# A change to a kernel

A Trainium2 kernel in raw Bass. Each change is traced through the code before it is run; then its result is given, and at the end why.

## The inputs

From the reference program:

~~~python
kernel_name = 'mk_seq_postln_d1_jaxref_r8_d1e1ea'
~~~

The reference program's inputs, by name, type and shape:

~~~text
L0_attn_x: float32 [2, 1024, 256]
L0_attn_wq_w: float32 [256, 256]
L0_attn_wq_b: float32 [256]
L0_attn_wk_w: float32 [64, 256]
L0_attn_wk_b: float32 [64]
L0_attn_wv_w: float32 [64, 256]
L0_attn_wv_b: float32 [64]
L0_attn_cp_w: float32 [256, 256]
L0_attn_cp_b: float32 [256]
L0_ffn_gate_w: float32 [16, 256]
L0_ffn_gate_b: float32 [16]
L0_ffn_w1_shared: float32 [256, 176]
L0_ffn_w2_shared: float32 [176, 256]
L0_ffn_w3_shared: float32 [256, 176]
L0_ffn_w1_routed: float32 [16, 256, 176]
L0_ffn_w2_routed: float32 [16, 176, 256]
L0_ffn_w3_routed: float32 [16, 256, 176]
~~~

## The kernel

This version passes the check below. Parts that the changes do not touch are left out, as marked.

~~~python
from contextlib import ExitStack
import concourse.bass as bass
import numpy as np
from concourse import mybir
F32 = mybir.dt.float32
F32R = mybir.dt.float32r
BF16 = mybir.dt.bfloat16
U16 = mybir.dt.uint16
U32 = mybir.dt.uint32
ALU = mybir.AluOpType
ACT = mybir.ActivationFunctionType
AX_X = mybir.AxisListType.X
P = 128
B, T, C = 2, 1024, 256
NH, G = 16, 4
NKV = NH // G
HD = C // NH
KVW = NKV * HD
KC = C // P
TT = T // P
HALF = 512
NHALF = T // HALF
TH = HALF // P
NE, HID, TOPK = 16, 176, 4
HALL = (NE + 1) * HID
NCH = -(-HALL // P)
NCR = NE * HID // P
LAST = HALL - (NCH - 1) * P
EPS = 1e-5
NEG = -1e30
I32 = mybir.dt.int32
GROUPS = B * T // HALF
PROBROWS = 3 * NE
PAIRS = ((0, 0), (0, 1), (0, 2), (1, 0), (1, 1), (2, 0))
ROWS = len(PAIRS) * HD
MROWS = 2
QROWS = ROWS + MROWS
NSLOT = 3
NPROB = 3
assert NHALF * NKV == TT
NREST = 4
WLOADQ, WLOADK, WLOADS1, WLOADS2 = 2, 5, 3, 4
WARM = 9
NT = B * TT
NX = NE + 1
KA, KB, KB2 = P, HID - P, 64
REG = B * T + P
META = 3 * TOPK
ROW = C + META
NTILE = 2 * -(-(B * T * TOPK // P + NE) // 2)
NRP = NTILE // 2
NSHP = NT // 2
EARLY = 4
NFULL = ((GROUPS - 1) * HALF * TOPK - NE * (P - 1)) // P // 4 * 4
NPAIR = NRP + NSHP
LASTR = EARLY + NRP - 1
MOST = (B * T * TOPK - P) // P + NE
assert MOST == NTILE - 1
ADDER = (("pool", "pool"), ("pe", "pe"), ("dve", "pool"), ("pe", "dve"), ("pe", "pool"), ("pe", "dve"), ("pe", "pool"), ("pe", "pe"))
SUMS = [(n, t) for n in range(NSHP) for t in range(2) if ADDER[n][t] == "pe"]
FIRST_LATE = [s for s in SUMS if s[0] >= 2][0]
POOLED = [(n, t) for n in range(NSHP) for t in range(2) if ADDER[n][t] == "pool"]
UNITS = [((n, 0), (n, 1)) for n in range(NSHP - 1)] + [((NSHP - 1, t),) for t in range(2)]
POWS_AFTER = {(0, 1): (0,), (2, 1): (1, 2), (4, 1): (3, 4)}
DVE_ORDER = [("sum", 2, 0), ("stat", 0), ("stat", 1), ("shift", 0), ("sum", 3, 1), ("shift", 1), ("stat", 2), ("stat", 3), ("shift", 2),
             ("sum", 5, 1), ("stat", 4), ("shift", 3), ("shift", 4), ("stat", 5), ("stat", 6), ("shift", 5), ("stat", 7), ("shift", 6),
             ("stat", 8), ("shift", 7), ("shift", 8)]
FAR = B * T * TOPK
NXS, NYS, NSEL = 3, 2, 6
NSCAT = 8
PAD0 = 5
HEADGROUPS = [(b, q, g) for b in range(B) for q in range(NHALF) for g in range(NKV)]
NK = len(HEADGROUPS)
def max_units(q):
    if q:
        return [(i, (h,), c, HALF, c0) for i in range(TH, TT) for h in range(G) for c0, c in ((0, HALF), (HALF, (i + 1) * P - HALF))]
    units = [(0, (0, 1, 2, 3), P, P, 0)] + [(1, (h, h + 1), 2 * P, 2 * P, 0) for h in (0, 2)]
    units += [(i, (h,), (i + 1) * P, HALF, 0) for i in (2, 3) for h in range(G)]
    return units
def last_max(k):
    return ("smax", k, len(max_units(HEADGROUPS[k][1])) - 1)
def exp_steps(q):
    return [(j, max(0, P * (j - TH * q)), j >= TH * q) for j in range(TH * (q + 1))]
def first_items(b):
    weights = [("wT", 0), ("wT", 1)] if b == 0 else []
    items = [("xT", b, k, 0) for k in range(KC)] + weights + [("proj", b, 0, 0), ("proj", b, 1, 0)]
    items += [("xT", b, k, 1) for k in range(KC)] + ([("wT", 2)] if b == 0 else [])
    return items + [("v", b), ("proj", b, 2, 0)]
def later_items(b):
    return [("proj", b, m, 1) for m in range(KC + 1)] + ([("wT", 3)] if b == 0 else [])
def rows_items(b, q):
    items = []
    for s in range(TH + 3):
        for lag, name in ((0, "yT"), (1, "cp"), (2, "ln"), (3, "x1T")):
            if 0 <= s - lag < TH:
                items.append((name, b, q * TH + s - lag))
    items += [("gate", b, q), ("route", b, q), ("rank", b, q)]
    return items + ([("list", 0)] if (b, q) == (B - 1, NHALF - 2) else [])
S_KINDS = ("proj", "v", "smax", "norm", "cp", "gate", "rank", "list")
T_KINDS = ("wT", "xT", "st", "mrow", "yT", "x1T")
STEPS = [(k, n) for k, (_, q, _) in enumerate(HEADGROUPS) for n in range(len(exp_steps(q)))]
STEP_NO = {s: n for n, s in enumerate(STEPS)}
def last_exp(k):
    return ("st", k, len(exp_steps(HEADGROUPS[k][1])) - 1, G - 1)
ORDER = """
# ... lines 106 to 116 left out
    after = {("wA", 0, 3): [("evac", 0)]}
# ... lines 118 to 150 left out
LASTU = [("wU", s) for s in range(10, NX)]
def rows_steps():
    b, q = B - 1, NHALF - 1
    steps = []
    for s in range(TH + 3):
        steps.append([(name, b, q * TH + s - lag) for lag, name in ((0, "yT"), (4, "logits"), (1, "cp"), (2, "ln"), (3, "x1T"))
                      if 0 <= s - lag < TH])
    steps += [[("gate", b, q)], [("route", b, q)], [("hits", b, q)], [("shares", b, q), ("rank", b, q)],
              [("counts", 1)], [("tiles", 1)], [("list", 1)]]
    return steps
SEQ = plan()
STEPS_LATE = rows_steps()
LATE = [item for step in STEPS_LATE for item in step]
SLOTS = dict(zip([(i, second) for i in range(-2, 2) for second in range(2)] + [(2, 0), (3, 0), (3, 1), (4, 0), (5, 0), (6, 0)],
                 STEPS_LATE))
def late(i, second):
    return SLOTS.get((i, second), [])
def count(*kinds):
    return {item: n + 1 for n, item in enumerate(i for i in SEQ + LATE if i[0] in kinds)}
S_NO, T_NO = count(*S_KINDS), count(*T_KINDS)
LAST_NORM = [i for i in SEQ if i[0] == "norm"][-1]
BEFORE_LATE = {"S": sum(i[0] in S_KINDS for i in SEQ), "T": sum(i[0] in T_KINDS for i in SEQ)}
PV_NO, EVAC_NO = count("pv"), count("evac")
PROJ_NO, CP_NO, LN_NO = count("proj"), count("cp"), count("ln")
SEL_NO = {item: n + 1 for n, item in enumerate(
    i for i in SEQ if i[0] == "st" and i[3] == G - 1 and exp_steps(HEADGROUPS[i[1]][1])[i[2]][2])}
LASTCP = ("cp", B - 1, TT - 1)
UNDER = 5
LAST_AT = {-2: LASTU[0:1], -1: LASTU[1:3], 0: LASTU[3:UNDER], 1: LASTU[UNDER:]}
LOWS_AFTER = {1: LASTU[0:1], 2: LASTU[1:2], 3: LASTU[2:]}
BASE, TOP = 16512, 229344
CONSTS, MASKS = 15, 10
ONES_PAIR = 1.0019378662109375
QAT = (1, 2, 0)
BOUNDED = "counted on the chip from 16 experts and 80 tiles"
WORDER = [i[1:] for i in SEQ if i[0] == "wsplit"]
AORDER = [u for u in WORDER if u[0] != "wB"]
BORDER = [u for u in WORDER if u[0] == "wB"]
def attention_moe(nc, x, wq_w, wq_b, wk_w, wk_b, wv_w, wv_b, cp_w, cp_b, gate_w, gate_b,
                  w1_shared, w2_shared, w3_shared, w1_routed, w2_routed, w3_routed,
                  rot_q, rot_k, expert_of, iota_e, out):
    xs_dram = nc.dram_tensor("xs_scratch", (NX * REG, ROW), F32, kind="Internal").ap()
    y4_dram = nc.dram_tensor("y4_scratch", (FAR, C), F32, kind="Internal").ap()
    ctx = ExitStack()
    with ctx:
        def sem(name):
            return ctx.enter_context(nc.semaphore(name))
        def pb(name, shape, dt=F32, stack=ctx):
            return stack.enter_context(nc.psum_tensor(name, shape, dt))
        place = [BASE]
        def sb(name, shape, dt=F32):
            width = 2 if dt is BF16 else 4
            size = -(-int(np.prod(shape[1:])) * width // 32) * 32
            t = nc.alloc_sbuf_tensor_at(name, shape, dt, offset=place[0])
            place[0] += size
            assert place[0] <= TOP, name
            return t
        ident = sb("ident", [P, P])
        ident_b = sb("ident_b", [P, P], BF16)
        mask_b = sb("mask_b", [P, P], BF16)
        tri_b = sb("tri_b", [P, P], BF16)
        ones_b = sb("ones_b", [P, P], BF16)
        eps_pow = sb("eps_pow", [P, TH])
        x1row = sb("x1row", [P, NT, ROW])
        padrow = sb("padrow", [P, ROW])
        cpb_b = sb("cpb_b", [P, C])
        gwT = sb("gwT", [P, KC, NE])
# ... lines 218 to 241 left out
        EI = sb("EI", [1, NTILE], I32)
        RI = sb("RI", [1, NTILE], I32)
        BI = sb("BI", [1, NE], I32)
        MX = sb("MX", [P, 2, G, TH])
        M2 = sb("M2", [P, MROWS, G * TH], BF16)
        MT = sb("MT", [MROWS * G * TH, P], BF16)
# ... lines 248 to 252 left out
        prs = sb("prs", [P, 2, 2, TOPK])
        sel = sb("sel", [P, NSEL, 2, 2])
        dst = sb("dst", [P, NSEL, 2], U32)
        st2 = sb("st2", [P, 2, 6])
        mv2 = sb("mv2", [P, NSHP, 2, 2])
        ve2 = sb("ve2", [P, NSHP, 2])
        rs2 = sb("rs2", [P, NSHP, 2])
        sh2 = sb("sh2", [P, NSHP, 2])
        work = place[0]
# ... lines 262 to 269 left out
        x1L = sb("x1L", [P, 2, KC, P])
# ... lines 271 to 288 left out
        y4 = sb("y4", [P, NT, TOPK, C])
# ... lines 290 to 309 left out
        KS = [sb("KS0", [QROWS, NKV, T], BF16)]
        V = [sb("V0", [P, TT, NKV, 2 * HD])]
# ... lines 312 to 315 left out
        QS = sb("QS", [QROWS, NSLOT, 2 * G, HALF], BF16)
# ... lines 317 to 319 left out
        O = sb("O", [P, 2, HALF])
# ... lines 321 to 332 left out
        psR = pb("psR", [P, HALF], F32, moe)
# ... lines 334 to 336 left out
        psR2 = pb("psR2", [P, HALF], F32, moe)
# ... lines 338 to 347 left out
        s_const = sem("s_const")
# ... lines 349 to 396 left out
        s_g = sem("s_g")
# ... lines 398 to 401 left out
        s_y0 = sem("s_y0")
        s_y1 = sem("s_y1")
        s_sel = sem("s_sel")
        s_ysc = [sem(f"s_ysc{i}") for i in range(NYS)]
        s_y4a = [sem(f"s_y4a_{i}") for i in range(NSHP)]
        s_y4b = [sem(f"s_y4b_{i}") for i in range(NSHP)]
        s_sum = sem("s_sum")
        s_added = sem("s_added")
        s_shift = sem("s_shift")
        s_st2 = sem("s_st2")
        s_var2 = sem("s_var2")
        s_rstd2 = sem("s_rstd2")
        s_norm2 = sem("s_norm2")
        s_out = sem("s_out")
        block = ctx.enter_context(nc.Block())
        x1 = x1row[:, :, 0:C]
        ID, WT, DT = slice(C, C + TOPK), slice(C + TOPK, C + 2 * TOPK), slice(C + 2 * TOPK, ROW)
        def tile_of(b, i):
            return b * TT + i
        def shared(m):
            return m < EARLY or m >= EARLY + NRP
        def shared_pair(m):
            return m if m < EARLY else m - NRP
        def sum_bank(n, t):
            c = slice(0, C) if t else slice(C, 2 * C)
            if (n, t) == (NSHP - 1, 1):
                return psR[:, c]
            return (psR[:, c], psR2[:, c], psX[:, 1 - t, :, :].rearrange("p k t -> p (k t)"),
                    psG[:, 1 - t, :, :].rearrange("p k t -> p (k t)"), psH[:, 0, c], psH[:, 1, c], psY[:, 0, c], psY[:, 1, c])[n]
        def weight_part(u):
            kind = u[0]
            if kind == "wA":
                return [a[:, u[1]:u[2], n, :] for a, n in ((wA, 0), (wA, 1), (wA_raw, 1))]
            return [a[:, u[1], n, :, :] for a, n in ((wU, 0), (wU, 1), (wU_raw, 1))]
        def loads_of(u):
            return {"wA": 2 if u[1] == 0 else 1, "wB": 4 if u[1] == 0 else 2, "wU": 2}[u[0]]
        @block.sync
        def _(sp):
            def xload(b, half):
                t0 = b * T + half * HALF
                i0 = b * TT + half * TH
                sp.dma_start(x1[:, i0:i0 + TH, :],
                             x[t0:t0 + HALF, :].rearrange("(i p) c -> p i c", p=P)).then_inc(s_x[b][half], 16)
            xload(0, 0)
            sp.dma_start(bk_n[:, :], wk_b.rearrange("(p a) -> p a", a=1)).then_inc(s_wk, 16)
# ... lines 447 to 450 left out
            def keys_part(b, half, part):
                c = slice(half * HALF, (half + 1) * HALF)
                sp.wait_ge((s_part1, s_part2, s_part3)[part], PROJ_NO[("proj", b, 0, half)])
                if (part, half) == (0, 0):
                    sp.wait_ge(s_ones[b], 2)
                for a, pair in enumerate(PAIRS):
                    if pair[1] == part:
                        sp.dma_start(KS[b][a * HD:(a + 1) * HD, :, c], kp[:, part, c]).then_inc(s_kload[b][half], 16)
            def queries_part(s, part):
                b, q, g = HEADGROUPS[2 * s]
                m = g // 2
                sp.wait_ge((s_part1, s_part2, s_part3)[part], PROJ_NO[("proj", b, 1 + m, q)])
                for a, pair in enumerate(PAIRS):
                    if pair[0] == part:
                        sp.dma_start(QS[a * HD:(a + 1) * HD, QAT[s % NSLOT], :, :],
                                     qp[:, m, part, q * HALF:(q + 1) * HALF]).then_inc(s_qload[s % NSLOT], 16)
# ... lines 467 to 503 left out
            def run(item):
                kind = item[0]
                if kind == "kload":
                    _, b, half = item
                    for part in range(3):
                        keys_part(b, half, part)
                        if (b, half) == (0, 0):
                            queries_part(0, part)
                elif kind == "qload":
                    s = item[1]
                    if s >= NSLOT:
                        last = 2 * (s - NSLOT) + 1
                        sp.wait_ge(s_T, T_NO[("st", last, len(exp_steps(HEADGROUPS[last][1])) - 1, G - 1)])
                    if s:
                        for part in range(3):
                            queries_part(s, part)
                    if s == 0:
                        xload(1, 0)
                        xload(1, 1)
                    if s == 3:
                        sp.wait_ge(s_const, CONSTS)
                        sp.dma_start(xs_dram[NE * REG:NE * REG + NE * P, :].rearrange("(m p) c -> p m c", p=P),
                                     padrow[:, :].unsqueeze(1).to_broadcast([P, NE, ROW])).then_inc(s_pad, 16)
                elif kind == "mrow":
                    k = item[1]
                    sp.wait_ge(s_Tfree, T_NO[item])
                    g = HEADGROUPS[k][2]
                    sp.dma_start(QS[ROWS:QROWS, QAT[(k // 2) % NSLOT], g % 2 * G:(g % 2 + 1) * G, :]
                                 .rearrange("s h (i t) -> s (h i) t", t=P), MT[:, :]).then_inc(s_mrow, 16)
                elif kind == "wload":
                    freed(item[1:])
                    load_weights(item[1:])
# ... lines 536 to 541 left out
            def pads(e0):
                if e0 == 0:
                    sp.wait_ge(s_bi, 1)
                _, rows = nc.values_load_multi_w_load_instructions(
                    BI[0:1, e0:e0 + 2], engines=(mybir.EngineType.SP,), min_val=0, max_val=NX * REG - P,
                    skip_runtime_bounds_check_because=BOUNDED)
                for row in rows:
                    sp.dma_start(xs_dram[bass.ds(row, P), :], padrow[:, :]).then_inc(s_pad, 16)
            sp.wait_ge(s_S, S_NO[("gate", B - 1, NHALF - 2)])
            sp.wait_ge(s_wlob, len(BORDER))
            sp.wait_ge(s_Sfree, S_NO[("list", 0)])
            for h in range(GROUPS - 1):
                sp.wait_ge(s_scat[h], 16 * TH * TOPK)
            for n in range(NRP):
# ... lines 556 to 559 left out
                if 2 * n == NFULL:
                    sp.wait_ge(s_Sfree, S_NO[("list", 1)])
                    sp.wait_ge(s_scat[GROUPS - 1], 16 * TH * TOPK)
                    sp.wait_ge(s_pad, 16 * NX)
# ... lines 564 to 575 left out
            for i in range(NYS):
                sp.wait_ge(s_ysc[i], 16 * len([n for n in range(MOST) if n // 2 % NYS == i]))
            y4_rows = y4_dram.rearrange("(i p k) c -> p i (k c)", p=P, k=TOPK)
            for n in range(NSHP):
                for i, s in ((2 * n, s_y4a[n]), (2 * n + 1, s_y4b[n])):
                    sp.dma_start(y4[:, i, :, :].rearrange("p k c -> p (k c)"), y4_rows[:, i, :]).then_inc(s, 16)
            for n in range(NSHP):
                sp.wait_ge(s_norm2, 2 * (n + 1))
                sp.dma_start(out[2 * n * P:2 * (n + 1) * P, :].rearrange("(i p) c -> p i c", p=P),
                             x1[:, 2 * n:2 * n + 2, :]).then_inc(s_out, 16)
            sp.wait_ge(s_out, 16 * NSHP)
        @block.gpsimd
        def _(pool):
            chain = [0]
            def link(ins):
                chain[0] += 1
                ins.then_inc(s_pool, 1)
                pool.wait_ge(s_pool, chain[0])
            for m in (ident, ident_b, mask_b, padrow):
                nc.gpsimd.memset(m[:, :], 0.0).then_inc(s_const, 1)
            for m in (tri_b, ones_b):
                nc.gpsimd.memset(m[:, :], 1.0).then_inc(s_const, 1)
            pool.wait_ge(s_const, 6)
            for m in (ident, ident_b):
                nc.gpsimd.affine_select(out=m[:, :], in_=m[:, :], compare_op=ALU.not_equal, fill=1.0, base=0,
                                        pattern=[[-1, P]], channel_multiplier=1).then_inc(s_const, 1)
            nc.gpsimd.affine_select(out=mask_b[:, :], in_=mask_b[:, :], compare_op=ALU.is_ge, fill=NEG, base=0,
                                    pattern=[[-1, P]], channel_multiplier=1).then_inc(s_const, 1)
            nc.gpsimd.affine_select(out=tri_b[:, :], in_=tri_b[:, :], compare_op=ALU.is_ge, fill=0.0, base=-1,
                                    pattern=[[1, P]], channel_multiplier=-1).then_inc(s_const, 1)
            nc.gpsimd.memset(eps_pow[:, :], -0.5).then_inc(s_const, 1)
            nc.gpsimd.memset(padrow[:, ID], -1.0).then_inc(s_const, 1)
            pool.dma_start(cp_n[:, :, :], cp_w.rearrange("(m p) c -> p m c", p=P)).then_inc(s_wload2, 16)
            pool.dma_start(cpb_b[:, :], cp_b.partition_broadcast(P)).then_inc(s_wload2, 16)
            pool.dma_start(gb_b[:, :], gate_b.partition_broadcast(P)).then_inc(s_wload2, 16)
            pool.dma_start(iota_b[:, :], iota_e.partition_broadcast(P)).then_inc(s_wload2, 16)
            nc.gpsimd.iota(x1row[:, :, DT], pattern=[[P * TOPK, NT], [1, TOPK]], base=-FAR, channel_multiplier=TOPK,
                           allow_small_or_imprecise_dtypes=True).then_inc(s_const, 1)
            nc.gpsimd.iota(jcol[:, :], pattern=[[0, 1]], base=0, channel_multiplier=1,
                           allow_small_or_imprecise_dtypes=True).then_inc(s_const, 1)
            nc.gpsimd.iota(j128[:, :], pattern=[[0, 1]], base=0, channel_multiplier=P,
                           allow_small_or_imprecise_dtypes=True).then_inc(s_const, 1)
            nc.gpsimd.memset(KS[1][:, :, :].bitcast(F32), ONES_PAIR).then_inc(s_ones[1], 1)
            nc.gpsimd.memset(V[1][:, :, :, HD:2 * HD], 1.0).then_inc(s_ones[1], 1)
            def scatter_rows(b, q, n):
                h = b * NHALF + q
                i, k = divmod(n, TOPK)
                if n == 0:
                    pool.wait_ge(s_slot, h + 1)
                    pool.wait_ge(s_const, CONSTS)
                nc.gpsimd.indirect_dma_start(
                    xs_dram, bass.IndirectOffsetOnAxis(ap=slotu[:, h, i, k:k + 1], axis=0),
                    x1row[:, tile_of(b, q * TH + i), :], None, bounds_check=NX * REG - 1,
                    oob_is_err=False).then_inc(s_scat[h], 16)
            def run(item):
                kind = item[0]
                if kind == "split":
                    _, b, m, half = item
                    n = PROJ_NO[("proj", b, m, half)] - 1
                    rows = KVW if m == 0 else P
                    part = (kp if m == 0 else qp[:, m - 1, :, :])[:, :, half * HALF:(half + 1) * HALF]
                    pool.wait_ge(s_part2, n + 1)
                    nc.gpsimd.tensor_tensor(part[:, 2, :], rest[0:rows, n % NREST, :], part[:, 1, :], ALU.subtract).then_inc(s_part3, 1)
                elif kind == "norm":
                    b, i = divmod(item[1], NHALF * NKV)
                    if item[1] == 0:
                        pool.wait_ge(s_wload2, 16 * WLOADS2)
                    if i == 0:
                        pool.wait_ge(s_T, T_NO[("xT", b, KC - 1, NHALF - 1)])
                    row = x1[:, tile_of(b, i), :]
                    nc.gpsimd.tensor_tensor(row, row, cpb_b[:, :], ALU.add).then_inc(s_res, 1)
                elif item in SEL_NO:
                    _, k, n, _ = item
                    pool.wait_ge(s_Tfree, T_NO[item])
                    blk = prob[:, (PV_NO[("pv", k, n)] - 1) % NPROB, :, 0:P]
                    nc.gpsimd.affine_select(out=blk, in_=blk, compare_op=ALU.is_ge, fill=0.0, base=0,
                                            pattern=[[0, G], [1, P]], channel_multiplier=-1).then_inc(s_diag, 1)
                elif kind == "cp":
                    n = CP_NO[item] - 1
                    pool.wait_ge(s_var, n + 1)
                    nc.gpsimd.tensor_tensor(rs1[:, n % 3, :], ve1[:, n % 3, :], eps_pow[:, 0:1], ALU.pow).then_inc(s_rs1, 1)
                    pool.wait_ge(s_rs1, n + 1)
                    nc.gpsimd.tensor_scalar(sh1[:, n % 3, :], mv1[:, n % 3, 0:1], rs1[:, n % 3, 0:1], -1.0,
                                            ALU.mult, ALU.mult).then_inc(s_rstd, 1)
                elif kind == "wzero":
                    pool.wait_ge(s_part3, len(PROJ_NO))
                    pool.wait_ge(s_Sfree, max(S_NO[("v", B - 1)], S_NO[("proj", B - 1, KC, 1)]))
                    nc.gpsimd.memset(wB_raw[:, :, :], 0.0).then_inc(s_wzero, 1)
                elif kind == "wsplit":
                    u = item[1:]
                    if u[0] == "wB":
                        return
                    pool.wait_ge(s_whi, WORDER.index(u) + 1)
                    hi, lo, raw = weight_part(u)
                    nc.gpsimd.tensor_tensor(lo, raw, hi.bitcast(F32), ALU.subtract).then_inc(s_wlo, 1)
                elif kind == "scat":
                    scatter_rows(*item[1:])
            for item in SEQ:
                run(item)
            pool.wait_ge(s_pv, len(PV_NO))
            nc.gpsimd.memset(w_[:, :, :], 0.0).then_inc(s_gzero, 1)
            for n in range(TH):
                run(("cp", B - 1, TT - TH + n))
                for u in LOWS_AFTER.get(n, ()):
                    pool.wait_ge(s_whi2, LASTU.index(u) + 1)
                    hi, lo, raw = weight_part(u)
                    nc.gpsimd.tensor_tensor(lo, raw, hi.bitcast(F32), ALU.subtract).then_inc(s_wlo2, 1)
            def send(n):
                pool.wait_ge(s_sel, n + 1)
                for t, s in enumerate((s_y0, s_y1)):
                    if 2 * n + t == MOST:
                        return
                    pool.wait_ge(s, EARLY + n + 1)
                    nc.gpsimd.indirect_dma_start(
                        y4_dram, bass.IndirectOffsetOnAxis(ap=dst[:, n % NSEL, t:t + 1], axis=0),
                        ys[:, n % NYS, t, :], None, bounds_check=FAR - 1, oob_is_err=False).then_inc(s_ysc[n % NYS], 16)
            for n in range(NSCAT):
                scatter_rows(B - 1, NHALF - 1, n)
            for n in range(NRP):
                send(n)
                if NSCAT + n < TH * TOPK:
                    scatter_rows(B - 1, NHALF - 1, NSCAT + n)
            def token_rows(n, t):
                i = 2 * n + t
                pool.wait_ge((s_y4a, s_y4b)[t][n], 16)
                link(nc.gpsimd.tensor_tensor(y4[:, i, 0:2, :], y4[:, i, 0:2, :], y4[:, i, 2:4, :], ALU.add))
                link(nc.gpsimd.tensor_tensor(y4[:, i, 0, :], y4[:, i, 0, :], y4[:, i, 1, :], ALU.add))
                if n >= EARLY:
                    pool.wait_ge((s_y0, s_y1)[t], n + NRP + 1)
                nc.gpsimd.tensor_tensor(x1[:, i, :], x1[:, i, :], y4[:, i, 0, :], ALU.add).then_inc(s_added, 1)
            def rstd(u):
                n, t0 = UNITS[u][0]
                c = slice(t0, t0 + len(UNITS[u]))
                pool.wait_ge(s_var2, u + 1)
                nc.gpsimd.tensor_tensor(rs2[:, n, c], ve2[:, n, c], eps_pow[:, 0:len(UNITS[u])], ALU.pow).then_inc(s_rstd2, 1)
            for n, t in POOLED:
                token_rows(n, t)
                for before in POWS_AFTER.get((n, t), ()):
                    rstd(before)
            for u in range(5, len(UNITS)):
                rstd(u)
        @block.scalar
        def _(act):
            for m in range(KC):
# ... lines 720 to 724 left out
            def run(item):
# ... lines 726 to 728 left out
                if kind == "st":
# ... lines 730 to 732 left out
                    if h == 0 and step >= NPROB:
                        act.wait_ge(s_pv, step - NPROB + 1)
                    act.wait_ge(s_T, T_NO[item])
                    nc.scalar.activation(prob[:, step % NPROB, h, 0:HALF - c0], ps[:, 0:HALF - c0], ACT.Exp).then_inc(s_Tfree, 1)
                elif kind == "evac":
                    k = item[1]
# ... lines 739 to 829 left out
            def split_rows(m):
                act.wait_ge(s_xT, m + 1)
                if m >= 2:
                    act.wait_ge(s_up, m - 1)
                nc.scalar.copy(xh[:, m % 2, :, :, :], psX[:, :, :, :]).then_inc(s_xh, 1)
            def first_hidden(m):
                if m:
                    act.wait_ge(s_z, m)
                    act.wait_ge(s_tanh, m)
                act.wait_ge(s_up, m + 1)
                nc.scalar.copy(h1[:, :, :], psH[:, :, 0:HID]).then_inc(s_h1, 1)
            def tanh(m):
                if m:
                    act.wait_ge(s_g, m)
                if shared(m):
                    act.wait_ge(s_h1, m + 1)
                    src = h1
                else:
                    act.wait_ge(s_z, m + 1)
                    src = z
                nc.scalar.activation(t_[:, :, :], src[:, :, :], ACT.Tanh, scale=0.5).then_inc(s_tanh, 1)
            def split_gated(m):
                act.wait_ge(s_gT, m + 1)
                if m >= 2:
                    act.wait_ge(s_down, m - 1)
                nc.scalar.copy(gh[:, m % 2, :, :, :], psG[:, :, :, :]).then_inc(s_gh, 1)
            def scaled(m):
                if shared(m):
                    return
                n = m - EARLY
                act.wait_ge(s_down, m + 1)
                act.wait_ge(s_sel, n + 1)
                if n >= NYS:
                    act.wait_ge(s_ysc[n % NYS], 32 * (n // NYS))
                for t, done in enumerate((s_y0, s_y1)):
                    nc.scalar.activation(ys[:, n % NYS, t, :], psY[:, t, 0:C], ACT.Identity,
                                         scale=sel[:, n % NSEL, t, 0:1]).then_inc(done, 1)
# ... lines 867 to 885 left out
                    act.wait_ge(s_w[u], 32)
                    hi, lo, raw = weight_part(u)
                    nc.scalar.copy(hi, raw).then_inc(s_whi2, 1)
            for u, unit in enumerate(UNITS):
                act.wait_ge(s_shift, u + 1)
                for n, t in unit:
                    row = x1[:, 2 * n + t, :]
                    nc.scalar.activation(row, sum_bank(n, t) if (n, t) in SUMS else row, ACT.Identity, scale=rs2[:, n, t:t + 1],
                                         bias=sh2[:, n, t:t + 1]).then_inc(s_norm2, 1)
        @block.vector
        def _(dve):
            chain = [0]
            def link(ins):
                chain[0] += 1
                ins.then_inc(s_dve, 1)
                dve.wait_ge(s_dve, chain[0])
# ... lines 902 to 905 left out
            def route_hits(tiles):
                idf = x1row[:, tiles, ID]
                link(nc.vector.tensor_tensor(
                    hit[:, :, :, :], iota_b[:, :].unsqueeze(1).unsqueeze(1).to_broadcast([P, TH, TOPK, NE]),
                    idf.unsqueeze(3).to_broadcast([P, TH, TOPK, NE]), ALU.is_equal))
                with nc.allow_low_precision("0 or 1 and their sums below 2, exact in bf16"):
                    nc.vector.tensor_reduce(out=pick[:, :, :], in_=hit[:, :, :, :].rearrange("p i k e -> p i e k"),
                                            op=ALU.add, axis=AX_X).then_inc(s_pick, 1)
            def route_shares(tiles):
                link(nc.vector.tensor_reduce(out=tsum[:, :, 0], in_=top[:, :, 0:TOPK], op=ALU.add, axis=AX_X))
                link(nc.vector.reciprocal(trec[:, :, :], tsum[:, :, :]))
                nc.vector.scalar_tensor_tensor(out=x1row[:, tiles, WT], in0=top[:, :, 0:TOPK], scalar=0.5,
                                               in1=trec[:, :, :].to_broadcast([P, TH, TOPK]), op0=ALU.mult, op1=ALU.mult)
# ... lines 919 to 1083 left out
            def low_rows(m):
                dve.wait_ge(s_xh, m + 1)
                nc.vector.tensor_tensor(xl[:, m % 2, :, :, :], psX[:, :, :, :], xh[:, m % 2, :, :, :].bitcast(F32),
                                        ALU.subtract).then_inc(s_xl, 1)
            def product(m):
                dve.wait_ge(s_h1, m + 1)
                if m:
                    dve.wait_ge(s_g, m)
                nc.vector.tensor_tensor(z[:, :, :], h1[:, :, :], psH[:, :, HID:2 * HID], ALU.mult).then_inc(s_z, 1)
            def gated(m):
                dve.wait_ge(s_tanh, m + 1)
                dve.wait_ge(s_z, m + 1)
                if m:
                    dve.wait_ge(s_gT, m)
                else:
                    dve.wait_ge(s_gzero, 1)
                nc.vector.scalar_tensor_tensor(out=w_[:, :, 0:HID], in0=t_[:, :, :], scalar=1.0, in1=z[:, :, :],
                                               op0=ALU.add, op1=ALU.mult)
                nc.vector.scalar_tensor_tensor(out=w_[:, :, KA + KB2:KA + KB2 + KB], in0=t_[:, :, KA:HID], scalar=1.0,
                                               in1=z[:, :, KA:HID], op0=ALU.add, op1=ALU.mult).then_inc(s_g, 1)
            def low_gated(m):
                dve.wait_ge(s_gh, m + 1)
                nc.vector.tensor_tensor(gl[:, m % 2, :, :, :], psG[:, :, :, :], gh[:, m % 2, :, :, :].bitcast(F32),
                                        ALU.subtract).then_inc(s_gl, 1)
            def match(n):
                j = n % NSEL
                dve.wait_ge(s_xs[n % NXS], 32 * (n // NXS + 1))
                if n >= NSEL:
                    dve.wait_ge(s_y0, EARLY + n - NSEL + 1)
                    dve.wait_ge(s_y1, EARLY + n - NSEL + 1)
                    dve.wait_ge(s_ysc[n % NYS], 32 * ((n - NSEL) // NYS + 1))
                for t in range(2):
# ... lines 1116 to 1121 left out
                link(nc.vector.tensor_reduce(out=sel[:, j, :, :], in_=prs[:, :, :, :], op=ALU.add, axis=AX_X))
                nc.vector.tensor_scalar(dst[:, j, :], sel[:, j, :, 1], float(FAR), None, ALU.add).then_inc(s_sel, 1)
            def scaled(m):
                if not shared(m):
                    return
                dve.wait_ge(s_down, m + 1)
                n = shared_pair(m)
                if n == 0 or n >= EARLY:
                    for h in range(GROUPS - 1 if n == 0 else GROUPS):
                        dve.wait_ge(s_scat[h], 16 * TH * TOPK)
                for t, s in enumerate((s_y0, s_y1)):
                    row = x1[:, 2 * n + t, :]
                    nc.vector.scalar_tensor_tensor(out=row, in0=psY[:, t, 0:C], scalar=0.5, in1=row,
                                                   op0=ALU.mult, op1=ALU.add).then_inc(s, 1)
            for i in range(-2, NPAIR + 2):
                if 0 <= i < NPAIR:
                    gated(i)
                if i - 2 >= 0 and i - 2 != LASTR:
                    scaled(i - 2)
                if i + 2 < NPAIR:
                    low_rows(i + 2)
                    if not shared(i + 2):
                        if 2 * (i + 2 - EARLY) in (0, NFULL):
                            dve.wait_ge(s_Sfree, S_NO[("list", int(i + 2 > EARLY))])
                        match(i + 2 - EARLY)
                if 0 <= i + 1 < NPAIR:
# ... lines 1148 to 1153 left out
                    run(item)
                if i - 1 == LASTR:
                    scaled(LASTR)
            def token_rows(n, t):
                i = 2 * n + t
                row = x1[:, i, :]
                dve.wait_ge((s_y4a, s_y4b)[t][n], 16)
                link(nc.vector.tensor_tensor(y4[:, i, 0:2, :], y4[:, i, 0:2, :], y4[:, i, 2:4, :], ALU.add))
                link(nc.vector.tensor_tensor(y4[:, i, 0, :], y4[:, i, 0, :], y4[:, i, 1, :], ALU.add))
                link(nc.vector.tensor_tensor(row, row, y4[:, i, 0, :], ALU.add))
            def statistics(u):
                for n, t in UNITS[u]:
                    row = x1[:, 2 * n + t, :]
                    if ADDER[n][t] == "pe":
                        dve.wait_ge(s_sum, max(SUMS.index(u_) for u_ in SUMS if u_[0] == n and (n < NSHP - 1 or u_ == (n, t))) + 1)
                        row = sum_bank(n, t)
                    elif ADDER[n][t] == "pool":
                        dve.wait_ge(s_added, POOLED.index((n, t)) + 1)
                    last = nc.vector.bn_stats(st2[:, t, :], row)
                link(last)
                for n, t in UNITS[u]:
                    last = nc.vector.bn_aggr(mv2[:, n, t, :], st2[:, t, :])
                link(last)
                n, t0 = UNITS[u][0]
                c = slice(t0, t0 + len(UNITS[u]))
                nc.vector.tensor_scalar(ve2[:, n, c], mv2[:, n, c, 1], EPS, None, ALU.add).then_inc(s_var2, 1)
            def shifts(u):
                n, t0 = UNITS[u][0]
                c = slice(t0, t0 + len(UNITS[u]))
                dve.wait_ge(s_rstd2, u + 1)
                nc.vector.scalar_tensor_tensor(out=sh2[:, n, c], in0=mv2[:, n, c, 0], scalar=-1.0, in1=rs2[:, n, c],
                                               op0=ALU.mult, op1=ALU.mult).then_inc(s_shift, 1)
            dve.wait_ge(s_y0, NPAIR)
            dve.wait_ge(s_y1, NPAIR)
            for step in DVE_ORDER:
                if step[0] == "sum":
                    token_rows(step[1], step[2])
                elif step[0] == "stat":
# ... lines 1192 to 1195 left out
        def _(pe):
            mm = nc.tensor.matmul
            pe.wait_ge(s_const, 6)
            for n in range(WARM):
                mm(psS[:, 0, :], ones_b[:, :], ones_b[:, :].unsqueeze(1).to_broadcast([P, HALF // P, P]), start=True, stop=True)
            pe.wait_ge(s_const, MASKS)
            def late_logits(i):
                for k in range(KC):
                    last = mm(psR[:, C + i * NE:C + (i + 1) * NE], x1L[:, i % 2, k, :], gwT[:, k, :],
                              start=(k == 0), stop=(k == KC - 1))
                return last
# ... lines 1207 to 1379 left out
            def keep_warm(count):
                for n in range(count):
                    mm(psG[:, :, :, :].rearrange("p t n k -> p (t n k)"), ones_b[:, :],
                       ones_b[:, :].unsqueeze(1).to_broadcast([P, HALF // P, P]), start=True, stop=True)
# ... lines 1384 to 1392 left out
            def tiles_of(m):
                return range(1 if m == LASTR else 2)
            def rows_back(m):
                if m:
                    pe.wait_ge(s_xl, m)
                if shared(m):
                    pe.wait_ge(s_x1, NT if m >= EARLY else 2 * EARLY)
                    n = shared_pair(m)
                    src = x1row[:, 2 * n:2 * n + 2, :]
                else:
                    n = m - EARLY
                    pe.wait_ge(s_xs[n % NXS], 32 * (n // NXS + 1))
                    src = xs[:, n % NXS, :, :]
                for t in tiles_of(m):
                    for k in range(KC):
                        last = nc.tensor.transpose(psX[:, t, k, :], src[:, t, k * P:(k + 1) * P], ident[:, :])
                last.then_inc(s_xT, 1)
            def expert(m, t):
                return slice(0, 1) if shared(m) else bass.ds(experts[m][t], 1)
# ... lines 1412 to 1438 left out
            def gated_back(m):
                pe.wait_ge(s_g, m + 1)
                if m:
                    pe.wait_ge(s_gl, m)
                for t in tiles_of(m):
                    for n in range(2):
                        last = nc.tensor.transpose(psG[:, t, n, :], w_[:, t, n * P:(n + 1) * P], ident[:, :])
                last.then_inc(s_gT, 1)
            def down(m):
                pe.wait_ge(s_gl, m + 1)
                if m:
                    pe.wait_ge(s_y0, m)
                    if m != LASTR:
                        pe.wait_ge(s_y1, m)
                for t in tiles_of(m):
                    e = expert(m, t)
                    j = m % 2
                    mm(psY[:, t, 0:C], gh[:, j, t, 0, :], wA[:, e, 0, :], start=True, stop=False)
                    mm(psY[:, t, 0:C], gh[:, j, t, 0, :], wA[:, e, 1, :], start=False, stop=False)
                    mm(psY[:, t, 0:C], gl[:, j, t, 0, :], wA[:, e, 0, :], start=False, stop=False)
                    mm(psY[:, t, 0:C], gh[:, j, t, 1, :], wB[:, e, :], start=False, stop=False)
                    last = mm(psY[:, t, 0:C], gl[:, j, t, 1, :], wB[:, e, :], start=False, stop=True)
                last.then_inc(s_down, 1)
            for i in range(-2, NPAIR + 1):
                if i + 2 < NPAIR:
                    rows_back(i + 2)
                if i - 1 == LASTR:
# ... lines 1466 to 1471 left out
                    keep_warm(2)
                if 0 <= i < NPAIR:
                    gated_back(i)
                if i - 1 >= 0 and i - 1 != LASTR:
                    down(i - 1)
                for item in late(i, 1):
                    run(item)
            for n, t in SUMS:
                if (n, t) == FIRST_LATE:
                    pe.wait_ge(s_y0, NPAIR)
                    pe.wait_ge(s_y1, NPAIR)
                pe.wait_ge((s_y4a, s_y4b)[t][n], 16)
                mm(sum_bank(n, t), ident[:, :], x1[:, 2 * n + t, :], start=True, stop=False)
                for k in range(TOPK):
                    last = mm(sum_bank(n, t), ident[:, :], y4[:, 2 * n + t, k, :], start=False, stop=(k == TOPK - 1))
                last.then_inc(s_sum, 1)
_INS = ['L0_attn_x', 'L0_attn_wq_w', 'L0_attn_wq_b', 'L0_attn_wk_w', 'L0_attn_wk_b', 'L0_attn_wv_w', 'L0_attn_wv_b',
        'L0_attn_cp_w', 'L0_attn_cp_b', 'L0_ffn_gate_w', 'L0_ffn_gate_b', 'L0_ffn_w1_shared', 'L0_ffn_w2_shared',
        'L0_ffn_w3_shared', 'L0_ffn_w1_routed', 'L0_ffn_w2_routed', 'L0_ffn_w3_routed']
# ... lines 1491 to 1493 left out
    def rotation(heads, per, scale):
        out = np.zeros((heads * HD, per * HD), np.float32)
        for h in range(heads):
            for i in range(half):
                c, s = scale * np.cos(h * theta[i]), scale * np.sin(h * theta[i])
                even, odd = h * HD + 2 * i, h * HD + 2 * i + 1
                to_even, to_odd = 2 * i * per + h % per, (2 * i + 1) * per + h % per
                out[even, to_even], out[odd, to_even] = c, -s
                out[odd, to_odd], out[even, to_odd] = c, s
        return out
# ... lines 1504 to 1507 left out
def kernel(**inputs):
# ... lines 1509 to 1514 left out
    for name, a in [(n, _np.ascontiguousarray(inputs[n])) for n in _INS] + shape_constants():
# ... lines 1516 to 1518 left out
        args.append(nc.dram_tensor(f"in_{name}_dram", a.shape, _mybir.dt.from_np(a.dtype), kind="ExternalInput").ap())
    args.append(nc.dram_tensor("out_0_dram", (B * T, C), _mybir.dt.float32, kind="ExternalOutput").ap())
# ... lines 1521 to 1524 left out
~~~

## The check

Each version is built for the chip and then run in the instruction-level simulator with its race detector on. The run must end, and the outputs must be finite and agree with the reference within bounds. A version can fail by a data race, a semaphore race, a deadlock, NaN or inf, wrong values, a read of memory that it has not written, or a refusal by the build. The simulator fills memory that was never written with NaN and refuses most reads of bytes that still belong to an earlier tile.

## Change 1, to the kernel above

~~~diff
--- before.py
+++ after.py
@@ -56,15 +56,14 @@
 LASTR = EARLY + NRP - 1
 MOST = (B * T * TOPK - P) // P + NE
 assert MOST == NTILE - 1
-ADDER = (("pool", "pool"), ("pe", "pe"), ("dve", "pool"), ("pe", "dve"), ("pe", "pool"), ("pe", "dve"), ("pe", "pool"), ("pe", "pe"))
+ADDER = (("pool", "dve"), ("pe", "pool"), ("pe", "pool"), ("pe", "pool"), ("pe", "pool"), ("pe", "pool"), ("pe", "dve"), ("pe", "pe"))
+GATHER = [2, 1, 0] + list(range(3, NT))
 SUMS = [(n, t) for n in range(NSHP) for t in range(2) if ADDER[n][t] == "pe"]
-FIRST_LATE = [s for s in SUMS if s[0] >= 2][0]
 POOLED = [(n, t) for n in range(NSHP) for t in range(2) if ADDER[n][t] == "pool"]
 UNITS = [((n, 0), (n, 1)) for n in range(NSHP - 1)] + [((NSHP - 1, t),) for t in range(2)]
-POWS_AFTER = {(0, 1): (0,), (2, 1): (1, 2), (4, 1): (3, 4)}
-DVE_ORDER = [("sum", 2, 0), ("stat", 0), ("stat", 1), ("shift", 0), ("sum", 3, 1), ("shift", 1), ("stat", 2), ("stat", 3), ("shift", 2),
-             ("sum", 5, 1), ("stat", 4), ("shift", 3), ("shift", 4), ("stat", 5), ("stat", 6), ("shift", 5), ("stat", 7), ("shift", 6),
-             ("stat", 8), ("shift", 7), ("shift", 8)]
+LAST_ORDER = [("stat", 0), ("stat", 1), ("shift", 0), ("stat", 2), ("shift", 1), ("stat", 3), ("shift", 2), ("stat", 4), ("shift", 3),
+              ("sum", 6, 1), ("shift", 4), ("stat", 5), ("stat", 6), ("shift", 5), ("stat", 7), ("shift", 6), ("shift", 7), ("stat", 8),
+              ("shift", 8)]
 FAR = B * T * TOPK
 NXS, NYS, NSEL = 3, 2, 6
 NSCAT = 8
@@ -179,7 +178,7 @@
 LAST_AT = {-2: LASTU[0:1], -1: LASTU[1:3], 0: LASTU[3:UNDER], 1: LASTU[UNDER:]}
 LOWS_AFTER = {1: LASTU[0:1], 2: LASTU[1:2], 3: LASTU[2:]}
 BASE, TOP = 16512, 229344
-CONSTS, MASKS = 15, 10
+CONSTS, MASKS = 16, 10
 ONES_PAIR = 1.0019378662109375
 QAT = (1, 2, 0)
 BOUNDED = "counted on the chip from 16 experts and 80 tiles"
@@ -211,6 +210,7 @@
         tri_b = sb("tri_b", [P, P], BF16)
         ones_b = sb("ones_b", [P, P], BF16)
         eps_pow = sb("eps_pow", [P, TH])
+        eps_c = sb("eps_c", [P, 1])
         x1row = sb("x1row", [P, NT, ROW])
         padrow = sb("padrow", [P, ROW])
         cpb_b = sb("cpb_b", [P, C])
@@ -253,9 +253,8 @@
         prs = sb("prs", [P, 2, 2, TOPK])
         sel = sb("sel", [P, NSEL, 2, 2])
         dst = sb("dst", [P, NSEL, 2], U32)
-        st2 = sb("st2", [P, 2, 6])
         mv2 = sb("mv2", [P, NSHP, 2, 2])
-        ve2 = sb("ve2", [P, NSHP, 2])
+        sd2 = sb("sd2", [P, NSHP, 2])
         rs2 = sb("rs2", [P, NSHP, 2])
         sh2 = sb("sh2", [P, NSHP, 2])
         work = place[0]
@@ -410,12 +409,13 @@
         s_shift = sem("s_shift")
         s_st2 = sem("s_st2")
         s_var2 = sem("s_var2")
-        s_rstd2 = sem("s_rstd2")
+        s_std2 = sem("s_std2")
         s_norm2 = sem("s_norm2")
         s_out = sem("s_out")
         block = ctx.enter_context(nc.Block())
         x1 = x1row[:, :, 0:C]
         ID, WT, DT = slice(C, C + TOPK), slice(C + TOPK, C + 2 * TOPK), slice(C + 2 * TOPK, ROW)
+        st2 = x1L[:, 0, 0, 0:6 * NT].rearrange("p (i a) -> p i a", i=NT)
         def tile_of(b, i):
             return b * TT + i
         def shared(m):
@@ -425,7 +425,7 @@
         def sum_bank(n, t):
             c = slice(0, C) if t else slice(C, 2 * C)
             if (n, t) == (NSHP - 1, 1):
-                return psR[:, c]
+                return psR2[:, c]
             return (psR[:, c], psR2[:, c], psX[:, 1 - t, :, :].rearrange("p k t -> p (k t)"),
                     psG[:, 1 - t, :, :].rearrange("p k t -> p (k t)"), psH[:, 0, c], psH[:, 1, c], psY[:, 0, c], psY[:, 1, c])[n]
         def weight_part(u):
@@ -576,14 +576,13 @@
             for i in range(NYS):
                 sp.wait_ge(s_ysc[i], 16 * len([n for n in range(MOST) if n // 2 % NYS == i]))
             y4_rows = y4_dram.rearrange("(i p k) c -> p i (k c)", p=P, k=TOPK)
-            for n in range(NSHP):
-                for i, s in ((2 * n, s_y4a[n]), (2 * n + 1, s_y4b[n])):
-                    sp.dma_start(y4[:, i, :, :].rearrange("p k c -> p (k c)"), y4_rows[:, i, :]).then_inc(s, 16)
-            for n in range(NSHP):
-                sp.wait_ge(s_norm2, 2 * (n + 1))
-                sp.dma_start(out[2 * n * P:2 * (n + 1) * P, :].rearrange("(i p) c -> p i c", p=P),
-                             x1[:, 2 * n:2 * n + 2, :]).then_inc(s_out, 16)
-            sp.wait_ge(s_out, 16 * NSHP)
+            for i in GATHER:
+                sp.dma_start(y4[:, i, :, :].rearrange("p k c -> p (k c)"), y4_rows[:, i, :]).then_inc((s_y4a, s_y4b)[i % 2][i // 2], 16)
+            for unit in UNITS:
+                i0, i1 = 2 * unit[0][0] + unit[0][1], 2 * unit[-1][0] + unit[-1][1] + 1
+                sp.wait_ge(s_norm2, i1)
+                sp.dma_start(out[i0 * P:i1 * P, :].rearrange("(i p) c -> p i c", p=P), x1[:, i0:i1, :]).then_inc(s_out, 16)
+            sp.wait_ge(s_out, 16 * len(UNITS))
         @block.gpsimd
         def _(pool):
             chain = [0]
@@ -604,6 +603,7 @@
             nc.gpsimd.affine_select(out=tri_b[:, :], in_=tri_b[:, :], compare_op=ALU.is_ge, fill=0.0, base=-1,
                                     pattern=[[1, P]], channel_multiplier=-1).then_inc(s_const, 1)
             nc.gpsimd.memset(eps_pow[:, :], -0.5).then_inc(s_const, 1)
+            nc.gpsimd.memset(eps_c[:, :], EPS).then_inc(s_const, 1)
             nc.gpsimd.memset(padrow[:, ID], -1.0).then_inc(s_const, 1)
             pool.dma_start(cp_n[:, :, :], cp_w.rearrange("(m p) c -> p m c", p=P)).then_inc(s_wload2, 16)
             pool.dma_start(cpb_b[:, :], cp_b.partition_broadcast(P)).then_inc(s_wload2, 16)
@@ -703,17 +703,9 @@
                 if n >= EARLY:
                     pool.wait_ge((s_y0, s_y1)[t], n + NRP + 1)
                 nc.gpsimd.tensor_tensor(x1[:, i, :], x1[:, i, :], y4[:, i, 0, :], ALU.add).then_inc(s_added, 1)
-            def rstd(u):
-                n, t0 = UNITS[u][0]
-                c = slice(t0, t0 + len(UNITS[u]))
-                pool.wait_ge(s_var2, u + 1)
-                nc.gpsimd.tensor_tensor(rs2[:, n, c], ve2[:, n, c], eps_pow[:, 0:len(UNITS[u])], ALU.pow).then_inc(s_rstd2, 1)
+            pool.wait_ge(s_g, NPAIR)
             for n, t in POOLED:
                 token_rows(n, t)
-                for before in POWS_AFTER.get((n, t), ()):
-                    rstd(before)
-            for u in range(5, len(UNITS)):
-                rstd(u)
         @block.scalar
         def _(act):
             for m in range(KC):
@@ -886,12 +878,23 @@
                     act.wait_ge(s_w[u], 32)
                     hi, lo, raw = weight_part(u)
                     nc.scalar.copy(hi, raw).then_inc(s_whi2, 1)
-            for u, unit in enumerate(UNITS):
+            def deviation(u):
+                n, t0 = UNITS[u][0]
+                c = slice(t0, t0 + len(UNITS[u]))
+                act.wait_ge(s_var2, u + 1)
+                nc.scalar.activation(sd2[:, n, c], mv2[:, n, c, 1], ACT.Sqrt, bias=eps_c[:, 0:1]).then_inc(s_std2, 1)
+            def normalised(u):
                 act.wait_ge(s_shift, u + 1)
-                for n, t in unit:
+                for n, t in UNITS[u]:
                     row = x1[:, 2 * n + t, :]
                     nc.scalar.activation(row, sum_bank(n, t) if (n, t) in SUMS else row, ACT.Identity, scale=rs2[:, n, t:t + 1],
                                          bias=sh2[:, n, t:t + 1]).then_inc(s_norm2, 1)
+            act.wait_ge(s_const, CONSTS)
+            for step in LAST_ORDER:
+                if step[0] == "stat":
+                    deviation(step[1])
+                elif step[0] == "shift":
+                    normalised(step[1])
         @block.vector
         def _(dve):
             chain = [0]
@@ -1133,9 +1136,18 @@
                     row = x1[:, 2 * n + t, :]
                     nc.vector.scalar_tensor_tensor(out=row, in0=psY[:, t, 0:C], scalar=0.5, in1=row,
                                                    op0=ALU.mult, op1=ALU.add).then_inc(s, 1)
+            def token_rows(n, t):
+                i = 2 * n + t
+                row = x1[:, i, :]
+                dve.wait_ge((s_y4a, s_y4b)[t][n], 16)
+                link(nc.vector.tensor_tensor(y4[:, i, 0:2, :], y4[:, i, 0:2, :], y4[:, i, 2:4, :], ALU.add))
+                link(nc.vector.tensor_tensor(y4[:, i, 0, :], y4[:, i, 0, :], y4[:, i, 1, :], ALU.add))
+                link(nc.vector.tensor_tensor(row, row, y4[:, i, 0, :], ALU.add))
             for i in range(-2, NPAIR + 2):
                 if 0 <= i < NPAIR:
                     gated(i)
+                if i - 2 == NPAIR - 1:
+                    token_rows(0, 1)
                 if i - 2 >= 0 and i - 2 != LASTR:
                     scaled(i - 2)
                 if i + 2 < NPAIR:
@@ -1154,13 +1166,6 @@
                     run(item)
                 if i - 1 == LASTR:
                     scaled(LASTR)
-            def token_rows(n, t):
-                i = 2 * n + t
-                row = x1[:, i, :]
-                dve.wait_ge((s_y4a, s_y4b)[t][n], 16)
-                link(nc.vector.tensor_tensor(y4[:, i, 0:2, :], y4[:, i, 0:2, :], y4[:, i, 2:4, :], ALU.add))
-                link(nc.vector.tensor_tensor(y4[:, i, 0, :], y4[:, i, 0, :], y4[:, i, 1, :], ALU.add))
-                link(nc.vector.tensor_tensor(row, row, y4[:, i, 0, :], ALU.add))
             def statistics(u):
                 for n, t in UNITS[u]:
                     row = x1[:, 2 * n + t, :]
@@ -1169,23 +1174,21 @@
                         row = sum_bank(n, t)
                     elif ADDER[n][t] == "pool":
                         dve.wait_ge(s_added, POOLED.index((n, t)) + 1)
-                    last = nc.vector.bn_stats(st2[:, t, :], row)
+                    last = nc.vector.bn_stats(st2[:, 2 * n + t, :], row)
                 link(last)
                 for n, t in UNITS[u]:
-                    last = nc.vector.bn_aggr(mv2[:, n, t, :], st2[:, t, :])
-                link(last)
-                n, t0 = UNITS[u][0]
-                c = slice(t0, t0 + len(UNITS[u]))
-                nc.vector.tensor_scalar(ve2[:, n, c], mv2[:, n, c, 1], EPS, None, ALU.add).then_inc(s_var2, 1)
+                    last = nc.vector.bn_aggr(mv2[:, n, t, :], st2[:, 2 * n + t, :])
+                last.then_inc(s_var2, 1)
             def shifts(u):
                 n, t0 = UNITS[u][0]
                 c = slice(t0, t0 + len(UNITS[u]))
-                dve.wait_ge(s_rstd2, u + 1)
+                dve.wait_ge(s_std2, u + 1)
+                link(nc.vector.reciprocal(rs2[:, n, c], sd2[:, n, c]))
                 nc.vector.scalar_tensor_tensor(out=sh2[:, n, c], in0=mv2[:, n, c, 0], scalar=-1.0, in1=rs2[:, n, c],
                                                op0=ALU.mult, op1=ALU.mult).then_inc(s_shift, 1)
             dve.wait_ge(s_y0, NPAIR)
             dve.wait_ge(s_y1, NPAIR)
-            for step in DVE_ORDER:
+            for step in LAST_ORDER:
                 if step[0] == "sum":
                     token_rows(step[1], step[2])
                 elif step[0] == "stat":
@@ -1459,6 +1462,12 @@
                     mm(psY[:, t, 0:C], gh[:, j, t, 1, :], wB[:, e, :], start=False, stop=False)
                     last = mm(psY[:, t, 0:C], gl[:, j, t, 1, :], wB[:, e, :], start=False, stop=True)
                 last.then_inc(s_down, 1)
+            def token_rows(n, t):
+                pe.wait_ge((s_y4a, s_y4b)[t][n], 16)
+                mm(sum_bank(n, t), ident[:, :], x1[:, 2 * n + t, :], start=True, stop=False)
+                for k in range(TOPK):
+                    last = mm(sum_bank(n, t), ident[:, :], y4[:, 2 * n + t, k, :], start=False, stop=(k == TOPK - 1))
+                last.then_inc(s_sum, 1)
             for i in range(-2, NPAIR + 1):
                 if i + 2 < NPAIR:
                     rows_back(i + 2)
@@ -1472,19 +1481,16 @@
                     keep_warm(2)
                 if 0 <= i < NPAIR:
                     gated_back(i)
+                if i - 1 == NPAIR - 1:
+                    token_rows(*SUMS[0])
                 if i - 1 >= 0 and i - 1 != LASTR:
                     down(i - 1)
                 for item in late(i, 1):
                     run(item)
-            for n, t in SUMS:
-                if (n, t) == FIRST_LATE:
-                    pe.wait_ge(s_y0, NPAIR)
-                    pe.wait_ge(s_y1, NPAIR)
-                pe.wait_ge((s_y4a, s_y4b)[t][n], 16)
-                mm(sum_bank(n, t), ident[:, :], x1[:, 2 * n + t, :], start=True, stop=False)
-                for k in range(TOPK):
-                    last = mm(sum_bank(n, t), ident[:, :], y4[:, 2 * n + t, k, :], start=False, stop=(k == TOPK - 1))
-                last.then_inc(s_sum, 1)
+            pe.wait_ge(s_y0, NPAIR)
+            pe.wait_ge(s_y1, NPAIR)
+            for n, t in SUMS[1:]:
+                token_rows(n, t)
 _INS = ['L0_attn_x', 'L0_attn_wq_w', 'L0_attn_wq_b', 'L0_attn_wk_w', 'L0_attn_wk_b', 'L0_attn_wv_w', 'L0_attn_wv_b',
         'L0_attn_cp_w', 'L0_attn_cp_b', 'L0_ffn_gate_w', 'L0_ffn_gate_b', 'L0_ffn_w1_shared', 'L0_ffn_w2_shared',
         'L0_ffn_w3_shared', 'L0_ffn_w1_routed', 'L0_ffn_w2_routed', 'L0_ffn_w3_routed']
~~~

### Trace

1. Hunks in order.
- `ADDER`, `GATHER`, `LAST_ORDER`: who sums each tile, and the gather and tail orders. `FIRST_LATE`, `POWS_AFTER`, `DVE_ORDER` go.
- `CONSTS` 16; new `eps_c`; `ve2` becomes `sd2`; `s_rstd2` becomes `s_std2`; `st2` becomes a view of `x1L`.
- `sum_bank(7,1)` moves from `psR` to `psR2`.
- SP: gathers in `GATHER` order, stores per unit.
- Pool: `eps_c` memset; `rstd` removed; a wait on `s_g`.
- ACT: `deviation` (Sqrt) and `normalised`, in `LAST_ORDER`.
- DVE: `token_rows(0,1)` before the last `scaled`; `statistics` and `shifts` rewritten.
- PE: `token_rows(*SUMS[0])` before `down(NPAIR-1)`; the rest after the two y waits.

2. Constants. `s_const` rises by 4+2 memsets (6), 2 selects (8), mask (9), tri (10), eps_pow (11), eps_c (12), padrow (13) and three iotas (16). `MASKS` 10 still lies before the new memset. ACT waits for 16 before reading `eps_c`, which closes that read.

3. Loop numbers. NTILE = 80, NRP = 40, NPAIR = 48, LASTR = 43. `SUMS` = (1,0),(2,0),(3,0),(4,0),(5,0),(6,0),(7,0),(7,1). `POOLED` = (0,0),(1,1),(2,1),(3,1),(4,1),(5,1). DVE takes (0,1) and (6,1). That makes 16 tiles, each once. `GATHER` is 2,1,0,3..15, also each once, and tile i uses semaphore `[i % 2][i // 2]`, as before.

4. Can the early sums deadlock? The gathers wait for `s_ysc` totals, so for routed sends up to n = 39, which need `s_y0` 44. That comes from ACT's scaled(43). PE blocks on `s_y4a[1]` only at i = 48, before down(47). DVE blocks on `s_y4b[0]` at i = 49, after scaled(46). Neither down(47) nor scaled(47) feeds a gather. Pool's `s_g` 48 comes from gated(47) at i = 47, ahead of DVE's block. No cycle appears.

5. Is x1 ready for the early sums? Tile 1 was written by DVE scaled(0). `match(39)` waits `s_y1` >= 4+39-6+1 = 38, so DVE has seen that write complete. Tile 2 was written by scaled(1); down(46) waits `s_y0` >= 46. Pool's (0,0) and (1,1) follow sends that waited to 44 or 43. For (4,1) and (5,1) Pool waits `s_y1` 45 and 46, matching pairs 44 and 45. For PE and DVE tiles with n >= 2 both y semaphores reach 48 first. These reads are closed.

6. `st2` takes 6*16 = 96 floats of the 128 in `x1L[:,0,0,:]`; the view is [P,16,6] and legal. `x1L` is read by the late logits matmuls, whose items belong to slots i <= 6, and statistics begin after `s_y0` 48. The layout lines around `x1L` are left out; nothing printed shows a second live owner. Each tile has its own slot, so the dropped second link leaves no reuse hazard.

7. Tail chain. Unit u: bn_stats, link, bn_aggr giving `s_var2` u+1; ACT Sqrt with bias `eps_c` giving `s_std2` u+1; DVE reciprocal, linked, then `sh2` giving `s_shift` u+1; ACT normalises. Both engines walk `LAST_ORDER`: stat 0, stat 1, shift 0, ..., shift 7, stat 8, shift 8. For shift 0 DVE needs ACT's deviation(0), earlier in ACT's list. For shift 7 it needs deviation(7), again earlier. The value is 1/sqrt(var+eps), as before. `s_norm2` reaches 2 for unit 0, 15 for unit 7, 16 for unit 8, and SP's `i1` gives those numbers. `s_out` is 16*9 for nine stores.

8. `s_sum` counts: stat 1 waits for 1, stat 2 for 2, stat 6 for 6, stat 7 for 7, stat 8 for 8. Those match the positions in `SUMS`. `s_added` positions for (0,0) up to (5,1) are 1 to 6 and match too.

9. Banks. (1,0) uses `psR2[:, C:2C]`; (2,0) `psX[:,1]`; (3,0) `psG[:,1]`; (4,0) and (5,0) the upper halves of the two `psH` tiles; (6,0) and (7,0) those of `psY`. Readers of psX, psG, psH and psY have finished once `s_y0` and `s_y1` are 48. Now (7,1) goes to `psR2[:, 0:C]`, the same 2 KiB bank as (1,0), since `psR2` is 512 fp32 wide.

10. Does anything order the (7,1) matmuls after the readers of (1,0)? The readers are DVE `bn_stats` in stat 1 and ACT's Identity in shift 1, both on `psR2[:, C:2C]`. Before (7,1), PE waits on `s_y0`, `s_y1` and `s_y4b[7]`. Scaled(47) on DVE precedes stat 1, so the y waits do not cover it. `s_y4b[7]` comes from a gather SP issues before its first `s_norm2` wait. PE never waits on `s_var2`, `s_shift` or `s_norm2`. No chain exists.

11. Does that matter when the columns are disjoint? `start=True` clears bits and not data, so (1,0)'s sum stays intact. But the Trainium skill's PSUM page says a TensorE write and a ScalarE or VectorE read in one bank and quadrant collide even at disjoint columns, and that the guard must be by bank. The old code kept to this: units of one bank wait for both sums, and (7,1) sat in `psR`, where no other sum was placed. The distance in time is large, as tile 15 is gathered last, so an actual overlap is unlikely; the ordering is still missing.

12. Weighing. Counts, deadlock, values and operands close. The one open place is `psR2`: PE's (7,1) write against ACT's and DVE's reads of (1,0), unordered in one bank. A detector that goes by ordering per bank would report it; one that goes by bytes or by simulated time would let it through. The forecast is a PSUM bank conflict, with moderate confidence.

Verdict before the run: it fails with a data race (chance of passing: 45 in 100).

### Result

The version failed with a data race.

~~~text
PsumBankConflict: PSUM bank conflict (core 0): PE WRITE(psR2) and the earlier Activation READ(psR2) both use PSUM bank 5, partitions 0-31, and nothing orders them: the earlier instruction is Activation instruction #826 and engine PE is only synchronized with Activation instructions through #820.
Prior Instruction I-4180 : ACT Activation wait:S[s_shift]>=2 out=[dt.float32@x1row_56_set+536:[[4288, 128], [1, 256]]] in=[dt.float32@psR2_set+256:[[512, 128], [1, 256]], dt.float32@sh2_101_set+2:[[16, 128], [1, 1]], dt.float32@rs2_100_set+2:[[16, 128], [1, 1]], 0] func=ActivationFunctionType.Identity  update:S[s_norm2]++1
Current Instruction I-14943 :  PE Matmult wait:S[s_y4b_7]>=16 out=[dt.float32@psR2_set:[[512, 128], [1, 256]]] in=[dt.float32@x1row_56_set+4020:[[4288, 128], [1, 256]], dt.float32@ident_49_set:[[128, 128], [1, 128]]] start_tensor_calc=True stop_tensor_calc=False tile_size=(128, 128) tile_position=(0, 0) 
~~~

## Trying a fix

Step 10 found it: I-14943 is PE's `(7,1)` write at `psR2` column 0, I-4180 is ACT's shift-1 read of `(1,0)` at offset 256, both in bank 5. The moved `sum_bank` line set it off; `psR`, which holds no other sum, keeps the banks apart.

~~~diff
--- before.py
+++ after.py
@@ -426,5 +426,5 @@
             c = slice(0, C) if t else slice(C, 2 * C)
             if (n, t) == (NSHP - 1, 1):
-                return psR2[:, c]
+                return psR[:, c]
             return (psR[:, c], psR2[:, c], psX[:, 1 - t, :, :].rearrange("p k t -> p (k t)"),
                     psG[:, 1 - t, :, :].rearrange("p k t -> p (k t)"), psH[:, 0, c], psH[:, 1, c], psY[:, 0, c], psY[:, 1, c])[n]
~~~

With `(7,1)` in `psR`, every sum has a bank of its own, and no tail reader can meet a later sum's write. Earlier users of `psR` likely finish before `s_y0` and `s_y1` reach 48, as in the passing kernel. No count, space or wait changes. The remaining risk is a fault after PE's last sum that the stopped run hid, such as in units 7 and 8 or in the output values. Chance of passing: 90 in 100.

The patched version passed the check.

The pass confirms that the patched version runs clean to the end, values included; it was not run on a chip. The patch cures the fault: (7,1) leaves the bank of (1,0) and no wait is added. It gives up only the move to `psR2`. By the code, a PE wait for `s_norm2` 4 before (7,1) would keep that move and order both readers before the write; it was not run. That earlier users of `psR` finish in time rested partly on left-out lines.

## Why change 1 failed

Two engines that use one PSUM bank and quadrant must be ordered, even at disjoint columns. The Trainium skill's PSUM page gives this rule, and the check applies it. Before the change, `sum_bank` put (7,1) in `psR`, which held no other sum. (1,0) and (1,1) did share a bank, but their statistics waited until both sums were written.

On a chip, accesses that overlapped would raise `PSUM_COLLISION` and mostly corrupt the read. Nothing excludes the overlap, though tile 15 is gathered last; how often it would occur is not run.

The trace in hindsight. The forecast was right, with the real cause: steps 9, 10 and 11 hold and decide the case. The result settles step 12's doubt about whether the detector judges by bank order or by bytes and time: it judges by bank and ordering. The pass of the patched version bears out step 12's statement that `psR2` was the one open place.

Recounted: `NPAIR` 48, 16 `s_const` increments, eight PE sums, six pooled and two on DVE, `match(39)` waiting for 38, `s_norm2` 15 for unit 7.

Step 6 rested partly on left-out layout lines. Step 11's "an actual overlap is unlikely" is an estimate, not run. The DVE `bn_stats` read that step 10 names is unordered with the same write by the code; the message names only the ACT read.

To carry over. When a change moves a PSUM result to another tensor, list every access by other engines in that 2 KiB bank on the quadrants the result covers, disjoint columns included, and find the wait that orders each before or after the moved write.
